# A change to a kernel

A Trainium2 kernel in raw Bass. Each change is traced through the code before it is run; then its result is given, and at the end why.

## The inputs

From the reference program:

~~~python
kernel_name = 'mk_gnn_ffn_d2_gnn_r16_7dde6c'
~~~

The reference program's inputs, by name, type and shape:

~~~text
x: float32 [3125, 256]
src: int32 [103125]
dst: int32 [103125]
edge_attr_8: float32 [103125, 8]
L0_gnn_W: float32 [256, 256]
L0_gnn_a_left: float32 [8, 32]
L0_gnn_a_right: float32 [8, 32]
L0_ffn_gate_w: float32 [256, 16]
L0_ffn_gate_b: float32 [16]
L0_ffn_w1: float32 [16, 256, 512]
L0_ffn_w2: float32 [16, 256, 512]
L0_ffn_w3: float32 [16, 512, 256]
L1_gnn_W1: float32 [256, 256]
L1_gnn_as1: float32 [256]
L1_gnn_ad1: float32 [256]
L1_gnn_b1: float32 [256]
L1_gnn_W2: float32 [256, 256]
L1_gnn_as2: float32 [256]
L1_gnn_ad2: float32 [256]
L1_gnn_b2: float32 [256]
L1_gnn_W3: float32 [256, 256]
L1_gnn_as3: float32 [256]
L1_gnn_ad3: float32 [256]
L1_gnn_b3: float32 [256]
L1_ffn_attention_mask: float32 [8, 1, 1, 256]
L1_ffn_wr: float32 [256, 1]
L1_ffn_br: float32 [1]
L1_ffn_w1: float32 [256, 1024]
L1_ffn_b1: float32 [1024]
L1_ffn_w2: float32 [1024, 256]
L1_ffn_b2: float32 [256]
~~~

## The kernel

This version passes the check below. Parts that the changes do not touch are left out, as marked.

~~~python
import numpy as np
import concourse.bass as bass
from concourse import mybir
from contextlib import ExitStack
F32 = mybir.dt.float32
BF16 = mybir.dt.bfloat16
I32 = mybir.dt.int32
ALU = mybir.AluOpType
ACT = mybir.ActivationFunctionType
AX = mybir.AxisListType
P = 128
N = 3125
D = 256
E = 103125
HEADS, CH = 8, 32
NB = -(-N // P)
NP = NB * P
DL = 16
SA, SC = 8, 392
NS = SA * SC
assert NS >= N and DL * SA == P
WIN = NP // DL
# ... lines 23 to 25 left out
ET = -(-E // P)
EC = -(-ET // P)
GROUP = 6
ECOL = ET + GROUP
SLOPE = 0.2
PAD = 4000.0
BIG = 1024.0
NEG = -1.0e30
WQ, WPQ = 2, WIN // 2
HG = P // CH
PASSES = HEADS // HG
FULL = N // P
PART = 5
NPART = NB // PART
EXTRA = N - FULL * P
# ... lines 41 to 52 left out
class Chain:
    def __init__(self, eng, sem, base=0):
        self.eng, self.sem, self.base, self.n = eng, sem, base, 0
    def __call__(self, ins):
        ins.then_inc(self.sem, 1)
        self.n += 1
        return ins
    def wait(self):
        self.eng.wait_ge(self.sem, self.base + self.n)
@phase
def edges_nodes_phase(nc, g, src, dst, x_in, w, a_l, a_r, hx, spare):
    with ExitStack() as ctx:
        sb = lambda n, s, d=F32: ctx.enter_context(nc.sbuf_tensor(n, s, d))
        sem = lambda n: new_semaphore(nc, g, n)
# ... lines 67 to 79 left out
        rows = sb("rows", [1, 4, WIN])
        zero = sb("zero_row", [1, WIN])
        psT = [ctx.enter_context(nc.psum_tensor(f"psT{i}", [P, 512], F32)) for i in range(2)]
        s_pad, s_in, s_ci, s_f, s_T, s_Tc, s_mm, s_mmd, s_mmb, s_v, s_w, s_wd, s_wr = (
            sem(n) for n in ("s_pad", "s_in", "s_ci", "s_f", "s_T", "s_Tc", "s_mm", "s_mmd", "s_mmb", "s_v",
                             "s_w", "s_wd", "s_wr"))
# ... lines 86 to 88 left out
        R = D + 2 * HEADS
# ... lines 90 to 97 left out
        st = sb("p0_st", [P, NB, 6])
        mv = sb("p0_mv", [P, NB, 2])
        rs = sb("p0_rs", [P, 2, NB])
        xT = sb("p0_xT", [P, 2, 2, P])
        wn = sb("p0_wn", [P, 2, D])
        wT = sb("p0_wT", [P, 2, D])
        A = sb("p0_A", [P, 2, 2 * HEADS])
        wx = sb("p0_wx", [P, 2, R])
        le = sb("p0_le", [P, HEADS * NB])
        lr = sb("p0_lr", [LR, 2, NL, P])
        psX = [ctx.enter_context(nc.psum_tensor(f"p0_x{i}", [P, 512], F32)) for i in range(2)]
        psH = [ctx.enter_context(nc.psum_tensor(f"p0_h{i}", [P, 512], F32)) for i in range(2)]
        psW = [ctx.enter_context(nc.psum_tensor(f"p0_w{i}", [P, 512], F32)) for i in range(2)]
        (s_xpad, s_st, s_mv, s_sq, s_rs, s_n, s_xT, s_xc, s_h, s_hc, s_wn, s_wT, s_wTc, s_z, s_a, s_wa, s_wx, s_le, s_l, s_lc,
         s_el) = (sem(f"p0_{n}") for n in ("s_xpad", "s_st", "s_mv", "s_sq", "s_rs", "s_n", "s_xT", "s_xc", "s_h", "s_hc",
                                           "s_wn", "s_wT", "s_wTc", "s_z", "s_a", "s_wa", "s_wx", "s_le", "s_l", "s_lc", "s_el"))
# ... lines 114 to 182 left out
                    nc.tensor.transpose(psT[n % 2][:, 0:r], ef[0:r, k, q, :], g["ident"][0:r, 0:r]).then_inc(s_T, 1)
# ... lines 184 to 186 left out
                    last = nc.tensor.transpose(psW[k][:, m * P:(m + 1) * P], wn[:, m, k * P:(k + 1) * P], g["ident"][:, :])
# ... lines 188 to 200 left out
                    last = nc.tensor.transpose(psX[b % 2][:, k * P:(k + 1) * P], x[:, b, k * P:(k + 1) * P], g["ident"][:, :])
# ... lines 202 to 217 left out
                nc.tensor.transpose(psW[j % 2][0:LR, 0:P], le[:, j * LR:(j + 1) * LR], g["ident"][:, :]).then_inc(s_l, 1)
# ... lines 219 to 276 left out
            def normalise(p):
                part = slice(p * PART, (p + 1) * PART)
                dve.wait_ge(s_x[p], 16 if p < NPART - 1 else 32)
                for b in range(p * PART, (p + 1) * PART):
                    cs(nc.vector.bn_stats(st[:, b, :], x[:, b, :]))
                cs.wait()
                for b in range(p * PART, (p + 1) * PART):
                    cs(nc.vector.bn_aggr(mv[:, b, :], st[:, b, :]))
                cs.wait()
                nc.vector.tensor_scalar(rs[:, 0, part], mv[:, part, 1], 1e-5, None, ALU.add).then_inc(s_mv, 1)
                dve.wait_ge(s_sq, p + 1)
                nc.vector.reciprocal(rs[:, 1, part], rs[:, 1, part]).then_inc(s_rs, 1)
                dve.wait_ge(s_rs, p + 1)
                for b in range(p * PART, (p + 1) * PART):
                    nc.vector.tensor_scalar(x[:, b, :], x[:, b, :], mv[:, b, 0:1], rs[:, 1, b:b + 1],
                                            ALU.subtract, ALU.mult).then_inc(s_n, 1)
# ... lines 293 to 368 left out
def adjacency_phase(nc, g, el, mask):
    with ExitStack() as ctx:
        sb = lambda n, s, d=F32: ctx.enter_context(nc.sbuf_tensor(n, s, d))
        sem = lambda n: new_semaphore(nc, g, n)
# ... lines 373 to 391 left out
        ps = [ctx.enter_context(nc.psum_tensor(f"cnt{i}", [P, 512], F32)) for i in range(4)]
        pm = [ctx.enter_context(nc.psum_tensor(f"maskrow{i}", [P, 512], F32)) for i in range(OUT)]
        s_k, s_c, s_st, s_oh, s_used, s_xst, s_xoh, s_xused, s_log, s_sum, s_maskD, s_maskA = (
            sem(n) for n in ("s_k", "s_c", "s_stage", "s_onehots", "s_used", "s_xstage", "s_xonehots", "s_xused",
                             "s_log", "s_summed", "s_mask_by_vector", "s_mask_by_scalar"))
# ... lines 397 to 424 left out
            nc.vector.tensor_scalar(minus[:, :], g["ident"][:, :], -1.0, None, ALU.mult).then_inc(s_k, 1)
            nc.vector.tensor_copy(identb[:, :], g["ident"][:, :]).then_inc(s_k, 1)
# ... lines 427 to 527 left out
        def _(act):
# ... lines 529 to 545 left out
            for w in range(WIN):
# ... lines 547 to 549 left out
                nc.scalar.activation(miss[:, w % ROWS, :], ps[w % 4][:, 0:SC], ACT.Relu, bias=b_neg[:, :],
                                     scale=NEG).then_inc(s_log, 1)
# ... lines 552 to 564 left out
        def _(sp):
            for j in range(ROWS):
                sp.sem_inc(s_out[j], 16)
            for w in range(WIN):
                s_copied, already = copied(w)
                sp.wait_ge(s_copied, already + (1 if by_vector(w) else OUT - 1))
# ... lines 571 to 579 stand in the diff
DROP_Q = 15
DROP_R = (N - L1_LOOPS) // DROP_Q
assert DROP_R * DROP_Q == N - L1_LOOPS and DROP_R <= P
@phase
def node_phase(nc, g, name, xt, x_in=None, y=None, y_in=None, x_out=None, xn_out=None, xn_store=None,
               gelu=False, layernorm=True, x_tile=None, gate=None, s_kept=None):
    with ExitStack() as ctx:
        sb = lambda n, s, d=F32: ctx.enter_context(nc.sbuf_tensor(f"{name}_{n}", s, d))
        sem = lambda n: new_semaphore(nc, g, f"{name}_{n}")
        ps = [ctx.enter_context(nc.psum_tensor(f"{name}_ps{i}", [P, 512], F32)) for i in range(4)]
        s_gelu, s_pad, s_sum, s_c, s_mv, s_sq, s_n, s_T, s_xt, s_out = (
            sem(n) for n in ("s_gelu", "s_pad", "s_sum", "s_c", "s_mv", "s_sq", "s_n", "s_T", "s_xt", "s_out"))
        s_in = [sem(f"s_in{i}") for i in range(NPART)]
        s_yin = [sem(f"s_yin{i}") for i in range(NPART)]
        if layernorm:
            x = x_tile if x_tile is not None else sb("x", [P, NB, D])
            xn = xn_out if xn_out is not None else sb("xn", [P, NB, D])
            st = sb("st", [P, NB, 6])
            mv = sb("mv", [P, NB, 2])
            rs = sb("rs", [P, 4, NB])
        else:
            xn = y
        if gate is not None:
            gate_dram, gw, logits = gate
# ... lines 604 to 635 left out
        def _(dve):
            c = Chain(dve, s_c)
            def add(p):
                part = slice(p * PART, (p + 1) * PART)
                dve.wait_ge(s_in[p], 16 if p < NPART - 1 else 32)
                if y is not None:
                    if y_in is not None:
                        dve.wait_ge(s_yin[p], 16)
                    if gelu:
                        dve.wait_ge(s_gelu, p + 1)
                    nc.vector.tensor_tensor(x[:, part, :], x[:, part, :], y[:, part, :], ALU.add).then_inc(s_sum, 1)
# ... lines 647 to 661 left out
            def normalise(p):
                part = slice(p * PART, (p + 1) * PART)
                dve.wait_ge(s_sq, p + 1)
                step(nc.vector.reciprocal(rs[:, 1, part], rs[:, 1, part]))
                for b in range(p * PART, (p + 1) * PART):
                    nc.vector.tensor_scalar(xn[:, b, :], x[:, b, :], mv[:, b, 0:1], rs[:, 1, b:b + 1],
                                            ALU.subtract, ALU.mult).then_inc(s_n, 1)
            if layernorm:
                nc.vector.memset(x[:, FULL, :], 0.0).then_inc(s_pad, 1)
                add(0)
# ... lines 672 to 682 stand in the diff
                    nc.vector.tensor_copy(xt[:, :, b * P:(b + 1) * P],
                                          ps[b % 4][:, 0:2 * P].rearrange("p (k n) -> p k n", k=2)).then_inc(s_xt, 1)
# ... lines 685 to 733 left out
def heads_phase(nc, g, hx, el, mask, y_dram):
    with ExitStack() as ctx:
        sb = lambda n, s, d=F32: ctx.enter_context(nc.sbuf_tensor(f"hd_{n}", s, d))
        sem = lambda n: new_semaphore(nc, g, f"hd_{n}")
# ... lines 738 to 743 left out
        spare = sb("spare", [1, 1])
# ... lines 745 to 752 left out
        s_lk, s_nm, s_ex, s_T, s_ev, s_mm, s_sum, s_rd, s_y, s_oT, s_yT, s_fold, s_lin, s_lexp, s_lone, s_lln, s_lneg, s_lout, s_lkept = (
            sem(n) for n in names)
# ... lines 755 to 832 left out
            nc.vector.tensor_reduce(fold[:, :], g["ident"][:, :].rearrange("p (j c) -> p c j", c=CH), AX.X,
                                    ALU.add).then_inc(s_fold, 1)
# ... lines 835 to 881 left out
        def _(pe):
# ... lines 883 to 892 left out
                    last = nc.tensor.transpose(psT[gi % 2][0:r, t * P:(t + 1) * P], sc[:, u % 3, c0:c0 + r], g["ident"][:, :])
# ... lines 894 to 920 left out
# ... lines 921 to 959 stand in the diff
                sp.dma_start(x[:, b:b + full, :],
                             x_in[b * P:(b + full) * P, :].rearrange("(b p) f -> p b f", p=P)).then_inc(s_in[p], 16)
                if full < PART:
                    sp.wait_ge(s_pad, 1)
                    sp.dma_start(x[0:EXTRA, FULL, :], x_in[FULL * P:N, :]).then_inc(s_in[p], 16)
# ... lines 965 to 967 left out
        def _(dve):
# ... lines 969 to 998 left out
            def normalise(b):
                nc.vector.tensor_scalar(x[:, b, :], x[:, b, :], mv[:, b, 0:1], rs[:, 1, b:b + 1],
                                        ALU.subtract, ALU.mult).then_inc(s_n, 1)
# ... lines 1002 to 1028 left out
            copy_h(NB - 1)
# ... lines 1030 to 1045 stand in the diff
            def second_root(group, n):
                act.wait_ge(s_mv, n)
                nc.scalar.activation(rs[:, 3, group], rs[:, 2, group], ACT.Sqrt, scale=float(D)).then_inc(s_sq, 1)
            def copy_x(b):
                act.wait_ge(s_xT, b + 1)
# ... lines 1051 to 1054 left out
            def copy_el(b):
                act.wait_ge(s_e, b + 1)
                w = min(P, NS - b * P)
                e = psE[b % 2][:, 0:w]
# ... lines 1059 to 1069 stand in the diff
                if b == first.stop - 1:
# ... lines 1071 to 1074 left out
            for b in range(NB - 3, NB):
# ... lines 1076 to 1097 stand in the diff
                    pe.wait_ge(s_xc, b - 1)
                for k in range(2):
                    last = nc.tensor.transpose(psX[b % 2][:, k * P:(k + 1) * P], x[:, b, k * P:(k + 1) * P], g["ident"][:, :])
                last.then_inc(s_xT, 1)
# ... lines 1102 to 1112 left out
                nc.tensor.matmul(psE[b % 2][:, 0:P], hx[:, b, D + 1:R1].broadcast_to([P, P]), g["ident"][:, :],
                                 start=True, stop=True).then_inc(s_e, 1)
            for b in range(NB + 2):
# ... lines 1116 to 1118 left out
                    project(b - 1)
# ... lines 1120 to 1126 stand in the diff
        sc = sb("scores", [P, 3, NS])
        pT = sb("probsT", [P, 2, 7 * P])
        yb = sb("y", [P, 2, D])
# ... lines 1130 to 1136 left out
        spare = sb("spare", [1, 1])
        psT = [ctx.enter_context(nc.psum_tensor(f"ly_psT{i}", [P, 1024], F32)) for i in range(2)]
        psO = [ctx.enter_context(nc.psum_tensor(f"ly_psO{i}", [P, 512], F32)) for i in range(2)]
        psX = ctx.enter_context(nc.psum_tensor("ly_psX", [P, 512], F32))
        psH = ctx.enter_context(nc.psum_tensor("ly_psH", [P, 512], F32))
        names = ("s_bias", "s_leaky", "s_nm", "s_has", "s_exp", "s_turned", "s_copied", "s_products", "s_sum", "s_rden",
                 "s_y", "s_gelu", "s_xT", "s_xc", "s_h", "s_hc", "s_e", "s_ec", "s_leaky_part", "s_nm_part")
# ... lines 1144 to 1149 stand in the diff
        EARLY = NB - 2
        @block.sync
        def _(sp):
            for l in range(LAYERS):
                sp.dma_start(bb[:, l, :], a[f"L1_gnn_b{l + 1}"].rearrange("(o n) -> o n", o=1).broadcast_to([P, D])).then_inc(s_bias, 16)
            for B in range(2, BLOCKS):
# ... lines 1156 to 1161 stand in the diff
                l, b, c = B // NB, B % NB, B % 3
# ... lines 1163 to 1170 left out
                nc.vector.tensor_tensor_reduce(out=sc[:, c, :], in0=sc[:, c, :], in1=mask[:, B % 2, :],
                                               scale=1.0, scalar=3.0e38, op0=ALU.add, op1=ALU.min,
# ... lines 1173 to 1227 left out
            def copy_el(B):
                l, b = B // NB, B % NB
                w = min(P, NS - b * P)
                dve.wait_ge(s_e, B + 1)
# ... lines 1232 to 1246 stand in the diff
                        first_maxima(l + 1, 0)
                    if following and b >= 1:
# ... lines 1249 to 1253 left out
                if following:
                    copy_el(B0 + NB - 2)
                    copy_x(B0 + NB - 1)
# ... lines 1257 to 1262 stand in the diff
                c = B % 3
# ... lines 1264 to 1269 left out
            def copy_out(B, gi):
# ... lines 1271 to 1274 left out
                w = TG[gi] * P
# ... lines 1276 to 1282 stand in the diff
                exps(B0, 0)
                exps(B0, 1)
                for b in range(NB):
                    for gi in range(4):
# ... lines 1287 to 1296 stand in the diff
                B, gi = n // 4, n % 4
# ... lines 1298 to 1304 left out
                    last = nc.tensor.transpose(psT[gi % 2][0:r, t * P:(t + 1) * P], sc[:, B % 3, c0:c0 + r], g["ident"][:, :])
# ... lines 1306 to 1323 left out
                    last = nc.tensor.transpose(psX[:, k * P:(k + 1) * P], yb[:, B % 2, k * P:(k + 1) * P], g["ident"][:, :])
# ... lines 1325 to 1333 left out
            def spread_el(B):
                l, b = B // NB, B % NB
                pe.wait_ge(s_hc, B + 1)
                if B:
# ... lines 1338 to 1343 stand in the diff
                transposes(B0 * 4)
                for b in range(NB):
                    for gi in range(4):
# ... lines 1347 to 1350 left out
                        if following and gi == 0 and b >= 2:
                            spread_el(B0 + b - 2)
                        if following and gi == 2 and b >= 1:
# ... lines 1354 to 1364 stand in the diff
HALF = CT * P // 2
assert NCH * CT == NB and HALF <= 512
HB = HID // P
NT = (2 * N + XE * (P - 1)) // P
# ... lines 1369 to 1375 stand in the diff
        gb = sb("gate_b", [P, XE])
        lg = sb("logits", [P, NB, XE])
# ... lines 1378 to 1388 left out
        before = sb("before", [P, P])
# ... lines 1390 to 1408 left out
        psv = ctx.enter_context(nc.psum_tensor("rt_ps_inverse", [P, 512], F32))
        back = sb("slot_source", [P, 3, NT])
# ... lines 1411 to 1416 stand in the diff
            sem(n) for n in ("s_in", "s_io", "s_c", "s_z", "s_e", "s_one", "s_hot", "s_rank", "s_zero", "s_clear",
                             "s_selectors", "s_inverse"))
        block = ctx.enter_context(nc.Block())
        rows = lambda b: P if b < FULL else EXTRA
        IOTAS = 9
        @block.sync
        def _(sp):
            sp.dma_start(gb[:, :], a["L0_ffn_gate_b"].rearrange("(o n) -> o n", o=1).broadcast_to([P, XE])).then_inc(s_in, 16)
            sp.wait_ge(s_zero, 1)
            for rows_ in spare:
                sp.dma_start(rows_[NP:NP + P, :], zero[:, :]).then_inc(s_clear, 16)
            sp.dma_start(dv[:, :], g["diag_dram"][L1_LOOPS:N].rearrange("(r q) -> r q", q=DROP_Q)).then_inc(s_din, 16)
# ... lines 1429 to 1434 stand in the diff
            sp.wait_ge(s_clear, 16 * len(spare))
# ... lines 1436 to 1454 left out
        def _(pe):
            pe.wait_ge(s_hot, 1)
            pe.wait_ge(s_io, IOTAS)
            for o, w in ((psw, before), (pst, ones)):
                nc.tensor.matmul(o[:, 0:FULL * XE], w[:, :], hot[:, 2, 0:FULL, :].rearrange("p b e -> p (b e)"),
                                 start=True, stop=True)
# ... lines 1461 to 1466 stand in the diff
                    r = rows(b)
# ... lines 1468 to 1471 left out
        @block.scalar
# ... lines 1473 to 1478 stand in the diff
            wide = lambda v: v.rearrange("p (b o) -> p b o", o=1).broadcast_to([P, NB, XE])
            blocks = lambda p: p[:, 0:NB * XE].rearrange("p (b e) -> p b e", b=NB)
# ... lines 1481 to 1551 left out
            step(nc.vector.tensor_scalar(back[:, 0, :], back[:, 0, :], -1.0, 1.0, ALU.mult, ALU.add))
# ... lines 1553 to 1559 stand in the diff
        x = tile("x", [P, NB, D])
        xn = tile("xn", [P, NB, D])
        logits = ctx.enter_context(nc.psum_tensor("rn_ps_logits", [P, 512], F32))
        with ExitStack() as first:
            xt = first.enter_context(nc.sbuf_tensor("xt1", [P, 2, NP], F32))
            y = first.enter_context(nc.sbuf_tensor("y1", [P, NB, D], F32))
# ... lines 1566 to 1572 stand in the diff
        sb = lambda n, s, d=F32: ctx.enter_context(nc.sbuf_tensor(f"moe_{n}", s, d))
        sem = lambda n: new_semaphore(nc, g, f"moe_{n}")
        WS = XE // 2
# ... lines 1576 to 1584 left out
        s_w = [sem(f"s_w12_{i}") for i in range(WS)]
        s_x = [sem(f"s_x{i}") for i in range(2)]
        s_st = sem("s_added")
        s_xt, s_xc, s_h1, s_h2, s_sil, s_hid, s_o, s_y = (
# ... lines 1589 to 1591 left out
        ident = g["ident"]
# ... lines 1593 to 1692 left out
MB = MH // P
# ... lines 1694 to 1700 stand in the diff
        w1 = sb("w1", [P, 2, MH])
# ... lines 1702 to 1709 stand in the diff
        low = sb("low", [P, P])
# ... lines 1711 to 1713 left out
        hid = sb("hidden", [P, 2, MB, CT * P])
# ... lines 1715 to 1741 stand in the diff
                sp.dma_start(out[b * P:(b + n) * P, :].rearrange("(b p) f -> p b f", p=P), res[:, b:b + n, :]).then_inc(s_st, 16)
            sp.dma_start(out[FULL * P:N, :], res[0:EXTRA, FULL, :]).then_inc(s_st, 16)
            sp.wait_ge(s_st, 16 * (NPART + 1))
        @block.gpsimd
# ... lines 1746 to 1761 stand in the diff
                for k in range(2):
                    last = nc.tensor.matmul(psw[c % 2][:, 0:WCOLS], wr[:, k:k + 1].broadcast_to([P, P]),
                                            xt[:, k, c * WCOLS:(c + 1) * WCOLS], start=k == 0, stop=k == 1)
                last.then_inc(s_w, 1)
# ... lines 1766 to 1790 left out
                    outputs(c - 1)
# ... lines 1792 to 1798 stand in the diff
                                     bias=br[:, :]).then_inc(s_row, 1)
            act.wait_ge(s_in, 64)
# ... lines 1801 to 1817 left out
            outputs(NCH - 1)
# ... lines 1819 to 1825 stand in the diff
                dve.wait_ge(s_row, ((b + 1) * P - 1) // WCOLS + 1)
                nc.vector.scalar_tensor_tensor(spread[:, b, :], row[:, b * P:(b + 1) * P], 1.0, g["ident"][:, :],
# ... lines 1828 to 1834 stand in the diff
                if b:
                    c(nc.vector.tensor_scalar(junk[:, 0:b * P], row[:, 0:b * P], mine, None, ALU.is_ge, ALU.add,
# ... lines 1837 to 1846 left out
                c.wait()
            for i in range(1, 4):
                c(nc.vector.tensor_tensor(cnt[:, 0, :], cnt[:, 0, :], cnt[:, i, :], ALU.add))
# ... lines 1850 to 1856 stand in the diff
                    dve.wait_ge(s_y2, o - 1)
                nc.vector.tensor_tensor(tmp[:, o % 2, :], ff[:, o, :], b2[:, :], ALU.add).then_inc(s_y1, 1)
                dve.wait_ge(s_y1, o + 1)
                nc.vector.scalar_tensor_tensor(res[:, o, :], tmp[:, o % 2, :], ws[:, o:o + 1], res[:, o, :],
                                               ALU.mult, ALU.add).then_inc(s_y2, 1)
def program(nc, a, out):
    g = {"semaphores": []}
    with ExitStack() as ctx:
        sb = lambda n, s, d=F32: ctx.enter_context(nc.sbuf_tensor(n, s, d))
        dram = lambda n, s: nc.dram_tensor(n, s, F32).ap()
# ... lines 1867 to 1869 left out
        g["el_dram"] = dram("el_dram", [HEADS, NP])
        g["el_slope_dram"] = dram("el_slope_dram", [HEADS, NP])
# ... lines 1872 to 1878 stand in the diff
            sbh = lambda n, sh: s.enter_context(nc.sbuf_tensor(n, sh, F32))
            hx = sbh("hx0", [P, NB, D + 2 * HEADS])
            el = sbh("el_heads", [P, HG, 2, NS])
            mask = sbh("mask_heads", [P, 2, NS])
            with ExitStack() as early:
# ... lines 1884 to 1890 left out
                adjacency_phase(nc, g, el, mask)
            heads_phase(nc, g, hx, el, mask, y_dram)
# ... lines 1893 to 1915 stand in the diff
# ... lines 1916 to 1929 left out
~~~

## The check

Each version is built for the chip and then run in the instruction-level simulator with its race detector on. The run must end, and the outputs must be finite and agree with the reference within bounds. A version can fail by a data race, a semaphore race, a deadlock, NaN or inf, wrong values, a read of memory that it has not written, or a refusal by the build. The simulator fills memory that was never written with NaN and refuses most reads of bytes that still belong to an earlier tile.

## Change 1, to the kernel above

~~~diff
--- before.py
+++ after.py
@@ -571,9 +571,6 @@
                 sp.dma_start(view[w], logc[:, w % ROWS, :]).then_inc(s_out[w % ROWS], 16)
             for j in range(ROWS):
                 sp.wait_ge(s_out[j], 16 * (WIN // ROWS) + 16)
-def load_nodes(eng, tile, rows, sem):
-    eng.dma_start(tile[:, 0:FULL, :], rows[0:FULL * P, :].rearrange("(b p) f -> p b f", p=P)).then_inc(sem, 16)
-    eng.dma_start(tile[0:N - FULL * P, FULL, :], rows[FULL * P:N, :]).then_inc(sem, 16)
 def store_nodes(eng, tile, rows, sem):
     eng.dma_start(rows[0:FULL * P, :].rearrange("(b p) f -> p b f", p=P), tile[:, 0:FULL, :]).then_inc(sem, 16)
     eng.dma_start(rows[FULL * P:N, :], tile[0:N - FULL * P, FULL, :]).then_inc(sem, 16)
@@ -672,11 +669,12 @@
                 for p in range(NPART):
                     stats(p)
                     deviation(p)
-                    if p:
-                        normalise(p - 1)
+                    if y_in is not None:
+                        normalise(p)
                     if p + 1 < NPART:
                         add(p + 1)
-                normalise(NPART - 1)
+                    if y_in is None:
+                        normalise(p)
             if not layernorm:
                 for b in range(NB):
                     dve.wait_ge(s_T, b + 1)
@@ -921,39 +919,28 @@
             transpose_sums(BLOCKS - 1)
 R1 = D + 2
 LAYERS = 3
+LAST_GROUPS = (5, 10, 15, 20, 23, NB)
 @phase
-def node_project_phase(nc, g, x_in, wx, hx, el, mask, a):
+def node_project_phase(nc, g, x_in, x, wx, hx, el, mask):
     with ExitStack() as ctx:
         sb = lambda n, s, d=F32: ctx.enter_context(nc.sbuf_tensor(f"np_{n}", s, d))
         sem = lambda n: new_semaphore(nc, g, f"np_{n}")
-        x = sb("x", [P, NB, D])
         st = sb("st", [P, NB, 6])
         mv = sb("mv", [P, NB, 2])
         rs = sb("rs", [P, 4, NB])
         xT = sb("xT", [P, 2, 2, P])
-        av = sb("a", [P, LAYERS, 2, 2])
-        wT = sb("wT", [P, 2, D])
         psX = [ctx.enter_context(nc.psum_tensor(f"np_x{i}", [P, 512], F32)) for i in range(2)]
         psH = [ctx.enter_context(nc.psum_tensor(f"np_h{i}", [P, 512], F32)) for i in range(2)]
-        psW = [ctx.enter_context(nc.psum_tensor(f"np_w{i}", [P, 512], F32)) for i in range(2)]
         psE = [ctx.enter_context(nc.psum_tensor(f"np_e{i}", [P, 512], F32)) for i in range(2)]
-        names = ("s_pad", "s_c", "s_mv", "s_sqrt", "s_n", "s_xT", "s_xc", "s_h", "s_hc", "s_e", "s_ec",
-                 "s_wT", "s_wTc", "s_wa", "s_wx")
-        (s_pad, s_c, s_mv, s_sq, s_n, s_xT, s_xc, s_h, s_hc, s_e, s_ec, s_wT, s_wTc, s_wa, s_wx) = (
+        names = ("s_pad", "s_c", "s_mv", "s_sqrt", "s_n", "s_xT", "s_xc", "s_h", "s_hc", "s_e", "s_ec")
+        (s_pad, s_c, s_mv, s_sq, s_n, s_xT, s_xc, s_h, s_hc, s_e, s_ec) = (
             sem(n) for n in names)
-        s_w = [sem(f"s_w{l}") for l in range(LAYERS)]
-        s_a = [sem(f"s_a{l}") for l in range(LAYERS)]
         s_in = [sem(f"s_in{i}") for i in range(NPART)]
         s_first_masks = sem("s_first_masks")
         block = ctx.enter_context(nc.Block())
         GROUPS = (slice(0, 2 * PART), slice(2 * PART, NB))
         @block.sync
         def _(sp):
-            for l in range(LAYERS):
-                sp.dma_start(wx[l][:, :, 0:D], a[f"L1_gnn_W{l + 1}"].rearrange("(k p) n -> p k n", p=P)).then_inc(s_w[l], 16)
-                for i, n in enumerate(("as", "ad")):
-                    sp.dma_start(av[:, l, :, i:i + 1], a[f"L1_gnn_{n}{l + 1}"].rearrange("(k p o) -> p k o", p=P, o=1),
-                                 allow_slow_non_contiguous=True).then_inc(s_a[l], 16)
             for p in range(NPART):
                 b = p * PART
                 full = min(PART, FULL - b)
@@ -1030,16 +1017,6 @@
             dve.wait_ge(s_first_masks, 32)
         @block.scalar
         def _(act):
-            def weights(l):
-                for k in range(2):
-                    act.wait_ge(s_wT, 2 * l + k + 1)
-                    if l:
-                        act.wait_ge(s_wa, 2 * l)
-                    nc.scalar.activation(wT[:, k, :], psW[k][:, 0:D], ACT.Copy).then_inc(s_wTc, 1)
-                for k in range(2):
-                    act.wait_ge(s_wa, 2 * l + k + 1)
-                    nc.scalar.activation(wx[l][:, k, D:D + 1], psW[k][:, D + 1:D + 2], ACT.Copy, scale=1.0 - SLOPE).then_inc(s_wx, 1)
-                    nc.scalar.activation(wx[l][:, k, D + 1:R1], psW[k][:, D:D + 1], ACT.Copy, scale=-1.0).then_inc(s_wx, 1)
             def root(group, n):
                 act.wait_ge(s_mv, n)
                 nc.scalar.activation(rs[:, 1, group], rs[:, 0, group], ACT.Sqrt).then_inc(s_sq, 1)
@@ -1059,11 +1036,8 @@
                 nc.scalar.activation(el[:, 0, b * P:b * P + w], e, ACT.Copy)
                 nc.scalar.activation(el[:, 1, b * P:b * P + w], e, ACT.Copy, scale=SLOPE).then_inc(s_ec, 1)
             first, second = GROUPS
-            weights(0)
-            weights(1)
             root(first, 1)
             second_root(first, 2)
-            weights(2)
             for b in range(NB):
                 if b == first.stop - 2:
                     root(second, 3)
@@ -1076,22 +1050,6 @@
                 copy_el(b)
         @block.tensor
         def _(pe):
-            for l in range(LAYERS):
-                pe.wait_ge(s_w[l], 16)
-                if l:
-                    pe.wait_ge(s_wx, 4 * l)
-                for k in range(2):
-                    for m in range(2):
-                        last = nc.tensor.transpose(psW[k][:, m * P:(m + 1) * P], wx[l][:, m, k * P:(k + 1) * P], g["ident"][:, :])
-                    last.then_inc(s_wT, 1)
-                pe.wait_ge(s_wTc, 2 * l + 2)
-                pe.wait_ge(s_a[l], 32)
-                for k in range(2):
-                    for m in range(2):
-                        last = nc.tensor.matmul(psW[k][:, D:D + 2], wT[:, m, k * P:(k + 1) * P], av[:, l, m, :],
-                                                start=m == 0, stop=m == 1)
-                    last.then_inc(s_wa, 1)
-            pe.wait_ge(s_wx, 4)
             def transpose_x(b):
                 pe.wait_ge(s_n, b + 1)
                 if b >= 2:
@@ -1120,7 +1078,7 @@
                 if b >= 2:
                     spread_el(b - 2)
 @phase
-def layers_phase(nc, g, wx, hx, el, mask, y_last, a):
+def layers_phase(nc, g, wx, hx, el, mask, y_last, x1, x, xt, wr, br, a):
     with ExitStack() as ctx:
         sb = lambda n, s, d=F32: ctx.enter_context(nc.sbuf_tensor(f"ly_{n}", s, d))
         sem = lambda n: new_semaphore(nc, g, f"ly_{n}")
@@ -1144,6 +1102,20 @@
         (s_bias, s_lk, s_nm, s_has, s_ex, s_T, s_ev, s_mm, s_sum, s_rd, s_y, s_g, s_xT, s_xc, s_h, s_hc, s_e, s_ec, s_lkp, s_nmp) = (
             sem(n) for n in names)
         s_mask = [sem(f"s_mask{i}") for i in range(2)]
+        st = sb("st", [P, NB, 6])
+        mv = sb("mv", [P, NB, 2])
+        rs = sb("rs", [P, 2, NB])
+        s_xpad, s_x1, s_c, s_add, s_mv, s_sq, s_n, s_nT, s_xt, s_wr = (
+            sem(n) for n in ("s_x1_padded", "s_x1", "s_c", "s_added", "s_variance", "s_deviation", "s_normalised",
+                             "s_normalised_T", "s_xt", "s_router_w"))
+        ends = [min(e, NB) for e in LAST_GROUPS]
+        group_of = lambda e: range(ends[ends.index(e) - 1] if e != ends[0] else 0, e)
+        turned, upto = [], 0
+        for b in range(NB):
+            ready = max([e for e in ends if e + 2 <= b], default=0)
+            turned.append(range(upto, min(upto + 2, ready)))
+            upto = turned[-1].stop if turned[-1] else upto
+        late = range(upto, NB)
         block = ctx.enter_context(nc.Block())
         halves = (slice(0, CUT), slice(CUT, NS))
         BLOCKS = LAYERS * NB
@@ -1156,6 +1128,14 @@
                 sp.wait_ge(s_nm, B - 1)
                 b = B % NB
                 sp.dma_start(mask[:, B % 2, :], g["mask_dram"][b * P:(b + 1) * P, :]).then_inc(s_mask[B % 2], 16)
+                if B == (LAYERS - 1) * NB + 1:
+                    sp.dma_start(wr[:, :], a["L1_ffn_wr"].rearrange("(k p) o -> p (k o)", p=P),
+                                 allow_slow_non_contiguous=True).then_inc(s_wr, 16)
+                    sp.dma_start(br[:, :], a["L1_ffn_br"].rearrange("(o n) -> o n", o=1).broadcast_to([P, 1])).then_inc(s_wr, 16)
+                    sp.wait_ge(s_xpad, 1)
+                    sp.dma_start(x[:, 0:FULL, :], x1[0:FULL * P, :].rearrange("(b p) f -> p b f", p=P)).then_inc(s_x1, 16)
+                    sp.dma_start(x[0:EXTRA, FULL, :], x1[FULL * P:N, :]).then_inc(s_x1, 16)
+            sp.wait_ge(s_wr, 32)
         @block.vector
         def _(dve):
             def maxima(B):
@@ -1232,15 +1212,60 @@
                 e = psX[:, 2 * P:2 * P + w]
                 nc.vector.tensor_copy(el[1 - l % 2][:, 0, b * P:b * P + w], e)
                 nc.vector.tensor_scalar(el[1 - l % 2][:, 1, b * P:b * P + w], e, SLOPE, None, ALU.mult).then_inc(s_ec, 1)
+            c = Chain(dve, s_c)
+            def add(b):
+                if b == 0:
+                    dve.wait_ge(s_x1, 32)
+                dve.wait_ge(s_g, (LAYERS - 1) * NB + b + 1)
+                nc.vector.tensor_tensor(x[:, b, :], x[:, b, :], y_last[:, b, :], ALU.add).then_inc(s_add, 1)
+                dve.wait_ge(s_add, b + 1)
+                c(nc.vector.bn_stats(st[:, b, :], x[:, b, :]))
+                c.wait()
+                c(nc.vector.bn_aggr(mv[:, b, :], st[:, b, :]))
+            def variance(group):
+                blocks = slice(group.start, group.stop)
+                c.wait()
+                nc.vector.tensor_scalar(rs[:, 0, blocks], mv[:, blocks, 1], 1e-5, None, ALU.add).then_inc(s_mv, 1)
+            def normalise(group, n):
+                blocks = slice(group.start, group.stop)
+                dve.wait_ge(s_sq, n)
+                c(nc.vector.reciprocal(rs[:, 1, blocks], rs[:, 1, blocks]))
+                c.wait()
+                for b in group:
+                    nc.vector.tensor_scalar(y_last[:, b, :], x[:, b, :], mv[:, b, 0:1], rs[:, 1, b:b + 1],
+                                            ALU.subtract, ALU.mult).then_inc(s_n, 1)
+            def sum_rows(group):
+                dve.wait_ge(s_n, group.stop)
+                for b in group:
+                    c(nc.vector.tensor_tensor(x[:, b, :], x[:, b, :], y_last[:, b, :], ALU.add))
+            def copy_turned(b):
+                dve.wait_ge(s_nT, b + 1)
+                nc.vector.tensor_copy(xt[:, :, b * P:(b + 1) * P],
+                                      (psX, psH)[b % 2][:, 0:2 * P].rearrange("p (k n) -> p k n", k=2)).then_inc(s_xt, 1)
+            def finish(b):
+                if b >= 1:
+                    add(b - 1)
+                if b in ends:
+                    variance(group_of(b))
+                if b - 1 in ends:
+                    e = b - 1
+                    normalise(group_of(e), ends.index(e) + 1)
+                    sum_rows(group_of(e))
+                for m in turned[b]:
+                    copy_turned(m)
             for l in range(LAYERS):
                 following = l < LAYERS - 1
                 B0 = l * NB
                 if l == 0:
                     maxima(B0)
                 maxima(B0 + 1)
+                if not following:
+                    nc.vector.memset(x[:, FULL, :], 0.0).then_inc(s_xpad, 1)
                 for b in range(NB):
                     if b + 2 < NB:
                         maxima(B0 + b + 2)
+                    if not following:
+                        finish(b)
                     if following and b >= 2:
                         copy_el(B0 + b - 2)
                     if following and b == NB - 1:
@@ -1257,6 +1282,17 @@
                     copy_h(B0 + NB - 1)
                     copy_el(B0 + NB - 1)
                     first_maxima(l + 1, 1)
+            add(NB - 1)
+            variance(group_of(NB))
+            if NB - 1 in ends:
+                normalise(group_of(NB - 1), len(ends) - 1)
+            normalise(group_of(NB), len(ends))
+            for m in late:
+                copy_turned(m)
+            if NB - 1 in ends:
+                sum_rows(group_of(NB - 1))
+            sum_rows(group_of(NB))
+            c.wait()
         @block.scalar
         def _(act):
             def exps(B, j):
@@ -1276,7 +1312,13 @@
                 nc.scalar.activation(pT[:, gi % 2, 0:w], psT[gi % 2][:, 0:w], ACT.Copy).then_inc(s_ev, 1)
             def gelu(B):
                 act.wait_ge(s_y, B + 1)
-                nc.scalar.activation(yb[:, B % 2, :], yb[:, B % 2, :], ACT.Gelu).then_inc(s_g, 1)
+                row = yb[:, B % 2, :] if B // NB < LAYERS - 1 else y_last[:, B % NB, :]
+                nc.scalar.activation(row, row, ACT.Gelu).then_inc(s_g, 1)
+            def root(e):
+                group = group_of(e)
+                blocks = slice(group.start, group.stop)
+                act.wait_ge(s_mv, ends.index(e) + 1)
+                nc.scalar.activation(rs[:, 1, blocks], rs[:, 0, blocks], ACT.Sqrt).then_inc(s_sq, 1)
             for l in range(LAYERS):
                 following = l < LAYERS - 1
                 B0 = l * NB
@@ -1287,10 +1329,12 @@
                         copy_out(B0 + b, gi)
                         if gi % 2 == 1 and b + 1 < NB:
                             exps(B0 + b + 1, gi // 2)
-                        if gi == 1 and following and b >= 1:
+                        if gi == 1 and b >= 1:
                             gelu(B0 + b - 1)
-                if following:
-                    gelu(B0 + NB - 1)
+                        if gi == 3 and not following and b in ends:
+                            root(b)
+                gelu(B0 + NB - 1)
+            root(NB)
         @block.tensor
         def _(pe):
             def transposes(n):
@@ -1338,6 +1382,15 @@
                     pe.wait_ge(s_ec, B)
                 nc.tensor.matmul(psX[:, 2 * P:3 * P], hx[1 - l % 2][:, b, D + 1:R1].broadcast_to([P, P]), g["ident"][:, :],
                                  start=True, stop=True).then_inc(s_e, 1)
+            def turn_back(m):
+                if m < 2:
+                    pe.wait_ge(s_ec, (LAYERS - 1) * NB)
+                else:
+                    pe.wait_ge(s_xt, m - 1)
+                pe.wait_ge(s_n, m + 1)
+                for k in range(2):
+                    last = nc.tensor.transpose((psX, psH)[m % 2][:, k * P:(k + 1) * P], y_last[:, m, k * P:(k + 1) * P], g["ident"][:, :])
+                last.then_inc(s_nT, 1)
             for l in range(LAYERS):
                 following = l < LAYERS - 1
                 B0 = l * NB
@@ -1354,11 +1407,16 @@
                             transpose_x(B0 + b - 1)
                         if following and gi == 3 and b >= 1:
                             project(B0 + b - 1)
+                    if not following:
+                        for m in turned[b]:
+                            turn_back(m)
                 if following:
                     spread_el(B0 + NB - 2)
                     transpose_x(B0 + NB - 1)
                     project(B0 + NB - 1)
                     spread_el(B0 + NB - 1)
+            for m in late:
+                turn_back(m)
 XE, HID = 16, 512
 CT = 5
 NCH = NB // CT
@@ -1369,7 +1427,7 @@
 assert NT % 2 == 0
 NPAIR = NT // 2
 @phase
-def router_phase(nc, g, ps, xn_rows, s_kept, n_kept, tok, wgt, tile_e, spare, w3, a):
+def router_phase(nc, g, ps, xn_rows, s_kept, n_kept, tok, wgt, tile_e, spare, w3, wx, a):
     with ExitStack() as ctx:
         sb = lambda n, s, d=F32: ctx.enter_context(nc.sbuf_tensor(f"rt_{n}", s, d))
         sem = lambda n: new_semaphore(nc, g, f"rt_{n}")
@@ -1411,6 +1469,12 @@
         dv = ctx.enter_context(nc.sbuf_tensor("rt_loops", [DROP_R, DROP_Q], F32))
         s_din, s_dout = sem("s_diagonal_in"), sem("s_diagonal_out")
         s_w3 = sem("s_w3")
+        av = sb("a", [P, LAYERS, 2, 2])
+        wT = sb("wT", [P, 2, D])
+        psW = [ctx.enter_context(nc.psum_tensor(f"rt_w{i}", [P, 512], F32)) for i in range(2)]
+        s_wT, s_wTc, s_wa, s_wx = (sem(n) for n in ("s_wT", "s_wTc", "s_wa", "s_wx"))
+        s_w = [sem(f"s_w{l}") for l in range(LAYERS)]
+        s_a = [sem(f"s_a{l}") for l in range(LAYERS)]
         psw = ctx.enter_context(nc.psum_tensor("rt_ps_within", [P, 512], F32))
         pst = ctx.enter_context(nc.psum_tensor("rt_ps_total", [P, 512], F32))
         s_in, s_io, s_c, s_z, s_e, s_one, s_hot, s_rank, s_zero, s_clear, s_sel, s_inv = (
@@ -1429,6 +1493,11 @@
             sp.wait_ge(s_din, 16)
             sp.dma_start(diagonal(g, L1_LOOPS, DROP_R, DROP_Q), dv[:, :].rearrange("p (q o) -> p q o", o=1),
                          allow_slow_non_contiguous=True).then_inc(s_dout, 16)
+            for l in range(LAYERS):
+                sp.dma_start(wx[l][:, :, 0:D], a[f"L1_gnn_W{l + 1}"].rearrange("(k p) n -> p k n", p=P)).then_inc(s_w[l], 16)
+                for i, n in enumerate(("as", "ad")):
+                    sp.dma_start(av[:, l, :, i:i + 1], a[f"L1_gnn_{n}{l + 1}"].rearrange("(k p o) -> p k o", p=P, o=1),
+                                 allow_slow_non_contiguous=True).then_inc(s_a[l], 16)
             for e in range(XE):
                 sp.dma_start(w3[:, e], a["L0_ffn_w3"][e, :, :].rearrange("(k p) n -> p k n", p=P)).then_inc(s_w3, 16)
             sp.wait_ge(s_kept, n_kept)
@@ -1461,6 +1530,21 @@
                 last = nc.tensor.matmul(o[:, FULL * XE:NB * XE], w[0:EXTRA, :], hot[0:EXTRA, 2, FULL, :],
                                         start=True, stop=True)
             last.then_inc(s_rank, 1)
+            for l in range(LAYERS):
+                pe.wait_ge(s_w[l], 16)
+                if l:
+                    pe.wait_ge(s_wx, 4 * l)
+                for k in range(2):
+                    for m in range(2):
+                        last = nc.tensor.transpose(psW[k][:, m * P:(m + 1) * P], wx[l][:, m, k * P:(k + 1) * P], g["ident"][:, :])
+                    last.then_inc(s_wT, 1)
+                pe.wait_ge(s_wTc, 2 * l + 2)
+                pe.wait_ge(s_a[l], 32)
+                for k in range(2):
+                    for m in range(2):
+                        last = nc.tensor.matmul(psW[k][:, D:D + 2], wT[:, m, k * P:(k + 1) * P], av[:, l, m, :],
+                                                start=m == 0, stop=m == 1)
+                    last.then_inc(s_wa, 1)
             for i in range(2):
                 pe.wait_ge(s_sel, i + 1)
                 for b in range(NB):
@@ -1473,6 +1557,18 @@
         def _(act):
             act.wait_ge(s_z, 1)
             nc.scalar.activation(lg[:, :, :], lg[:, :, :], ACT.Exp).then_inc(s_e, 1)
+            def weights(l):
+                for k in range(2):
+                    act.wait_ge(s_wT, 2 * l + k + 1)
+                    if l:
+                        act.wait_ge(s_wa, 2 * l)
+                    nc.scalar.activation(wT[:, k, :], psW[k][:, 0:D], ACT.Copy).then_inc(s_wTc, 1)
+                for k in range(2):
+                    act.wait_ge(s_wa, 2 * l + k + 1)
+                    nc.scalar.activation(wx[l][:, k, D:D + 1], psW[k][:, D + 1:D + 2], ACT.Copy, scale=1.0 - SLOPE).then_inc(s_wx, 1)
+                    nc.scalar.activation(wx[l][:, k, D + 1:R1], psW[k][:, D:D + 1], ACT.Copy, scale=-1.0).then_inc(s_wx, 1)
+            for l in range(LAYERS):
+                weights(l)
         @block.vector
         def _(dve):
             c = Chain(dve, s_c)
@@ -1553,7 +1649,7 @@
             step(nc.vector.scalar_tensor_tensor(tok[:, :], back[:, 0, :], dummy[:, :], back[:, 1, :], ALU.mult, ALU.add))
             step(nc.vector.tensor_copy(wgt[:, :], back[:, 2, :]))
 @phase
-def routed_nodes_phase(nc, g, x_in, y_dram, x1, xn1, tok, wgt, tile_e, w3, a):
+def routed_nodes_phase(nc, g, x_in, y_dram, x1, xn1, tok, wgt, tile_e, w3, wx, a):
     with ExitStack() as ctx:
         tile = lambda n, s: ctx.enter_context(nc.sbuf_tensor(f"rn_{n}", s, F32))
         s_stored = new_semaphore(nc, g, "rn_s_stored")
@@ -1566,7 +1662,7 @@
             gw = first.enter_context(nc.sbuf_tensor("gate_w", [P, 2, XE], F32))
             node_phase(nc, g, "n1", xt, x_in=x_in, y=y, y_in=y_dram, x_out=x1, xn_out=xn, xn_store=xn1, x_tile=x,
                        gate=(a["L0_ffn_gate_w"], gw, logits), s_kept=s_stored)
-        router_phase(nc, g, logits, xn, s_stored, 32 + 16 * NPART, tok, wgt, tile_e, (x1, xn1), w3, a)
+        router_phase(nc, g, logits, xn, s_stored, 32 + 16 * NPART, tok, wgt, tile_e, (x1, xn1), w3, wx, a)
 @phase
 def moe_phase(nc, g, tile_e, tok, wgt, xn_rows, x_rows, w3, a):
     with ExitStack() as ctx:
@@ -1694,7 +1790,7 @@
 KK = N // 2 - 1
 assert int(0.5 * N) - 1 == KK
 @phase
-def mod_phase(nc, g, xt, xn, ff, a, x3, out):
+def mod_phase(nc, g, xt, ff, res, wr, br, a, out):
     with ExitStack() as ctx:
         sb = lambda n, s, d=F32: ctx.enter_context(nc.sbuf_tensor(f"mod_{n}", s, d))
         sem = lambda n: new_semaphore(nc, g, f"mod_{n}")
@@ -1702,8 +1798,6 @@
         w2 = sb("w2", [P, MB, D])
         b1 = sb("b1", [P, MB])
         b2 = sb("b2", [P, D])
-        wr = sb("wr", [P, 2])
-        br = sb("br", [P, 1])
         wt = sb("weights", [P, NB])
         row = sb("weights_row", [P, NP])
         junk = sb("junk", [P, NP], BF16)
@@ -1715,27 +1809,22 @@
         spread = sb("spread", [P, NB, P])
         WCHUNKS = 8
         WCOLS = NP // WCHUNKS
-        res = sb("res", [P, NB, D])
         tmp = sb("tmp", [P, 2, D])
         ps1 = [ctx.enter_context(nc.psum_tensor(f"mod_h{i}", [P, 512], F32)) for i in range(4)]
         pso = [ctx.enter_context(nc.psum_tensor(f"mod_o{i}", [P, 512], F32)) for i in range(2)]
         psw = [ctx.enter_context(nc.psum_tensor(f"mod_psw{i}", [P, 512], F32)) for i in range(2)]
-        names = ("s_wr", "s_in", "s_k", "s_w", "s_wt", "s_row", "s_res", "s_sum", "s_h", "s_hid", "s_o", "s_ff", "s_c",
+        names = ("s_in", "s_k", "s_w", "s_wt", "s_row", "s_h", "s_hid", "s_o", "s_ff", "s_c",
                  "s_y1", "s_y2", "s_st")
-        (s_wr, s_in, s_k, s_w, s_wt, s_row, s_res, s_sum, s_h, s_hid, s_o, s_ff, s_c, s_y1, s_y2, s_st) = (
+        (s_in, s_k, s_w, s_wt, s_row, s_h, s_hid, s_o, s_ff, s_c, s_y1, s_y2, s_st) = (
             sem(n) for n in names)
         block = ctx.enter_context(nc.Block())
         line = lambda v, n: v.rearrange("(o n) -> o n", o=1).broadcast_to([P, n])
         @block.sync
         def _(sp):
-            sp.dma_start(wr[:, :], a["L1_ffn_wr"].rearrange("(k p) o -> p (k o)", p=P), allow_slow_non_contiguous=True).then_inc(s_wr, 16)
-            sp.dma_start(br[:, :], line(a["L1_ffn_br"], 1)).then_inc(s_wr, 16)
             sp.dma_start(w1[:, :, :], a["L1_ffn_w1"].rearrange("(k p) n -> p k n", p=P)).then_inc(s_in, 16)
             sp.dma_start(b1[:, :], a["L1_ffn_b1"].rearrange("(m p) -> p m", p=P), allow_slow_non_contiguous=True).then_inc(s_in, 16)
             sp.dma_start(w2[:, :, :], a["L1_ffn_w2"].rearrange("(k p) n -> p k n", p=P)).then_inc(s_in, 16)
             sp.dma_start(b2[:, :], line(a["L1_ffn_b2"], D)).then_inc(s_in, 16)
-            sp.wait_ge(s_k, 3)
-            load_nodes(sp, res, x3, s_res)
             for p in range(NPART):
                 b, n = p * PART, min(PART, FULL - p * PART)
                 sp.wait_ge(s_y2, (p + 1) * PART)
@@ -1746,16 +1835,13 @@
         def _(pool):
             nc.gpsimd.memset(low[:, :], 1.0).then_inc(s_k, 1)
             nc.gpsimd.memset(up[:, :], 1.0).then_inc(s_k, 1)
-            pool.wait_ge(s_k, 3)
+            pool.wait_ge(s_k, 2)
             nc.gpsimd.affine_select(out=low[:, :], in_=low[:, :], compare_op=ALU.is_gt, fill=0.0, base=0,
                                     pattern=[[-1, P]], channel_multiplier=1).then_inc(s_k, 1)
             nc.gpsimd.affine_select(out=up[:, :], in_=up[:, :], compare_op=ALU.is_ge, fill=0.0, base=0,
                                     pattern=[[1, P]], channel_multiplier=-1).then_inc(s_k, 1)
-            pool.wait_ge(s_res, 32)
-            nc.gpsimd.tensor_tensor(res[:, :, :], res[:, :, :], xn[:, :, :], ALU.add).then_inc(s_sum, 1)
         @block.tensor
         def _(pe):
-            pe.wait_ge(s_wr, 32)
             for c in range(WCHUNKS):
                 if c >= 2:
                     pe.wait_ge(s_row, c - 1)
@@ -1792,7 +1878,6 @@
             outputs(NCH - 1)
         @block.scalar
         def _(act):
-            act.wait_ge(s_wr, 32)
             for c in range(WCHUNKS):
                 act.wait_ge(s_w, c + 1)
                 nc.scalar.activation(row[:, c * WCOLS:(c + 1) * WCOLS], psw[c % 2][:, 0:WCOLS], ACT.Identity,
@@ -1819,7 +1904,6 @@
         @block.vector
         def _(dve):
             c = Chain(dve, s_c)
-            nc.vector.memset(res[:, FULL, :], 0.0).then_inc(s_k, 1)
             c(nc.vector.memset(cnt[:, :, :], 0.0))
             c.wait()
             for b in range(NB):
@@ -1828,7 +1912,7 @@
                                                ALU.mult, ALU.mult, accum_out=wt[:, b:b + 1]).then_inc(s_wt, 1)
             dve.wait_ge(s_wt, NB)
             dve.wait_ge(s_row, WCHUNKS)
-            dve.wait_ge(s_k, 5)
+            dve.wait_ge(s_k, 4)
             dve.wait_ge(s_in, 64)
             for b in range(NB):
                 mine = wt[:, b:b + 1]
@@ -1850,7 +1934,6 @@
                 c.wait()
             c(nc.vector.scalar_tensor_tensor(ws[:, :], cnt[:, 0, :], float(KK), wt[:, :], ALU.is_lt, ALU.mult))
             c.wait()
-            dve.wait_ge(s_sum, 1)
             for o in range(NB):
                 dve.wait_ge(s_ff, o + 1)
                 if o >= 2:
@@ -1872,7 +1955,6 @@
         g["diag_dram"] = dram("diag_dram", [N])
         x1 = dram("x1", [NP + P, D])
         xn1 = dram("xn1_dram", [NP + P, D])
-        x3 = dram("x3", [N, D])
         g["ident"] = sb("ident", [P, P])
         y_dram = dram("y_dram", [NP, D])
         with ExitStack() as s:
@@ -1893,23 +1975,24 @@
         tok = sb("slot_token", [P, NT], I32)
         wgt = sb("slot_gate", [P, NT])
         tile_e = sb("tile_expert", [1, NT], I32)
+        wx = [sb(f"wx_{l}", [P, 2, R1]) for l in range(LAYERS)]
         with nc.sbuf_tensor("moe_w3", [P, XE, HB, D], F32) as w3:
-            routed_nodes_phase(nc, g, a["x"], y_dram, x1, xn1, tok, wgt, tile_e, w3, a)
+            routed_nodes_phase(nc, g, a["x"], y_dram, x1, xn1, tok, wgt, tile_e, w3, wx, a)
             moe_phase(nc, g, tile_e, tok, wgt, xn1, x1, w3, a)
         hxb = sb("hx_b", [P, NB, R1])
         y = hxb[:, :, 0:D]
+        x = sb("x3", [P, NB, D])
+        xt = sb("xt", [P, 2, NP])
+        wr = sb("wr", [P, 2])
+        br = sb("br", [P, 1])
         with ExitStack() as s:
             sbl = lambda n, sh: s.enter_context(nc.sbuf_tensor(n, sh, F32))
             hxa = sbl("hx_a", [P, NB, R1])
-            el = [sbl(f"el_{i}", [P, 2, NS]) for i in range(2)]
-            wx = [sbl(f"wx_{l}", [P, 2, R1]) for l in range(LAYERS)]
+            el = [sbl("el_0", [P, 2, NS]), x[:, :, :].rearrange("p b d -> p (b d)")[:, 0:2 * NS].rearrange("p (i n) -> p i n", i=2)]
             mask = sbl("ly_mask", [P, 2, NS])
-            node_project_phase(nc, g, x1, wx, hxa, el[0], mask, a)
-            layers_phase(nc, g, wx, (hxa, hxb), el, mask, y, a)
-        xt = sb("xt", [P, 2, NP])
-        xn = sb("xn3", [P, NB, D])
-        node_phase(nc, g, "n3", xt, x_in=x1, y=y, gelu=True, x_out=x3, xn_out=xn)
-        mod_phase(nc, g, xt, xn, y, a, x3, out)
+            node_project_phase(nc, g, x1, x, wx, hxa, el[0], mask)
+            layers_phase(nc, g, wx, (hxa, hxb), el, mask, y, x1, x, xt, wr, br, a)
+        mod_phase(nc, g, xt, y, x, wr, br, a, out)
 _INS = ["x", "src", "dst", "L0_gnn_W", "L0_gnn_a_left", "L0_gnn_a_right", "L0_ffn_gate_w", "L0_ffn_gate_b", "L0_ffn_w1",
         "L0_ffn_w2", "L0_ffn_w3", "L1_gnn_W1", "L1_gnn_as1", "L1_gnn_ad1", "L1_gnn_b1", "L1_gnn_W2", "L1_gnn_as2",
         "L1_gnn_ad2", "L1_gnn_b2", "L1_gnn_W3", "L1_gnn_as3", "L1_gnn_ad3", "L1_gnn_b3", "L1_ffn_wr", "L1_ffn_br",
~~~

### Trace

1. The diff, hunk by hunk.
- `load_nodes` is removed.
- `node_phase`: `normalise(p)` runs before `add(p + 1)` if `y_in` is given, otherwise after it.
- `node_project_phase`: weight preparation, `av`, `wT`, `psW` and their semaphores leave; `x` becomes a parameter.
- `layers_phase`: gains `st`, `mv`, `rs`, ten semaphores, `LAST_GROUPS`, loads of `wr`, `br` and `x`, and Gelu, add, layernorm and transposes of the last layer through `psX`/`psH`.
- `router_phase`: gains the weight preparation with `av`, `wT`, two `psW` banks and `s_w`, `s_a`, `s_wT`, `s_wTc`, `s_wa`, `s_wx`.
- `mod_phase`: loses its `res`, `wr`, `br` tiles and the Pool add; the `s_k` thresholds fall.
- `program`: `wx`, `x3`, `xt`, `wr`, `br` move outward; `el[1]` becomes a view of `x`.

2. `node_phase`. The one remaining printed call passes `y_in=y_dram`. Each trip is stats, deviation, `normalise(p)`, `add(p+1)`. `normalise` waits `s_sq >= p + 1`, which rests on `deviation(p)`, already issued. At p=4 no add follows and all five parts are normalised. The engine stalls more, but the printed waits keep their meaning.

3. Does `el[1]` fit in `x`? NS = 8·392 = 3136, so 2·NS = 6272 elements; `x` has 25·256 = 6400. Layer 0 writes `el[1 - 0]`, which layer 1 reads; layer 1 writes `el[0]`, which layer 2 reads. So `x` is free once block 49's maxima are finished. Node projection uses `x` for its own rows and writes only `el[0]`, in an earlier phase.

4. Can the memset or the load hit a live `el[1]`? The memset of `x[:, FULL, :]` covers elements 6144 to 6399, part of the slope row. It follows `maxima(50)` (as `first_maxima`) and `maxima(51)` on VectorE. The loads are issued at B=51 after `sp.wait_ge(s_nm, 50)`, so blocks 0 to 49 have their maxima. `sp.wait_ge(s_xpad, 1)` also orders the 53-row DMA after the memset. The waits inside `maxima` are left out; the semaphore `s_nm` gates the large write.

5. Does `s_xpad` block the queue for ever? The mask for block 51 is issued before that wait. VectorE needs only masks 50 and 51 to reach the memset. Mask 52 is needed afterwards, by `maxima(B0 + 2)`. No cycle.

6. Group schedule. `ends` is 5, 10, 15, 20, 23, 25. `turned[7]` = 0,1; `[8]` = 2,3; `[9]` = 4; `[12]` = 5,6; `[17]` = 10,11; `[22]` = 15,16; `[23]` = 17,18; `[24]` = 19; `late` = 20..24. Every block is transposed once, in order. Block 0 needs `s_n >= 1`, signalled in `finish(6)`; block 15 needs group 15..19, normalised in `finish(21)`. Good.

7. Deadlock between the three engines? `finish(5)` runs `add(4)`, waiting `s_g >= 55`. ScalarE issues `gelu(54)` in trip 5 after gi 1, then `root(5)` after gi 3; `variance` comes from the same `finish(5)`. `finish(6)` waits `s_sq >= 1`, already due. `finish(7)` waits `s_nT` from the end of TensorE's trip 7. TensorE needs ScalarE's copies and exponentials for blocks 7 and 8; the maxima of block 8 came in VectorE trip 6. For following layers the printed order already puts `project(B0 + b - 1)` at gi 3. At trip 23, `variance` precedes `copy_turned(17)`, so `root(23)` is satisfied. The tail: `add(24)` waits 75 Gelus, 25+25+25 supplied; `root(NB)` gives `s_sq` = 6; `turn_back(20)` waits `s_xt >= 19`, and trip 24 leaves 20. No cycle in printed lines.

8. PSUM. `turn_back(m)` for m<2 waits `s_ec >= 50`. VectorE's last `copy_el(49)` follows `copy_h(49)` on its queue, and `spread_el` waited on `s_hc`. Later m waits `s_xt >= m - 1`, meaning block m-2, the last user of that bank. The Trainium skill (PSUM) makes an overlap of two engines on one bank and quadrant an error; here reads of `psX` and writes of `psH` are in different banks.

9. VectorE read-after-write. The skill's VectorE page says its pipeline drain does not make this safe without a semaphore. `s_add` separates add from `bn_stats`; `c.wait()` separates stats, aggregate, variance and reciprocal; `s_sq` returns the root; `s_n` separates `normalise` from `sum_rows`. `y_last` is overwritten only after Gelu and add, and TensorE reads it after `s_n`. The final `x` is sum plus normalised, as `res` was. Padding rows of `x` are zero.

10. Router weights. Trip l: transposes give `s_wT` 2l+1, 2l+2; ScalarE copies give `s_wTc` 2l+2; matmuls give `s_wa`; four `s_wx` per layer release the next trip's `psW`. ScalarE has no later router work. Banks printed: logits, `psv`, `psW`×2, `psw`, `pst` = 6 of 8; lines 1390 to 1408 may hold more and are left out. `R1` and `LAYERS` are defined above the router.

11. `mod_phase`. Pool gives `s_k` 2, waits 2, then reaches 4; VectorE waits 4. `wr` and `br` were confirmed by `sp.wait_ge(s_wr, 32)`. `xt` has all 25 blocks. `ff` may overwrite `y`, since nothing printed reads the normalised rows there any more.

12. SBUF in `layers_phase`, bytes per partition: ident 512; `tok`, `wgt`, `tile_e` 768 (NT = 64); `wx` 6192; `hx_b` 25800; `x3` 25600; `xt` 25600; `wr`, `br` 12; `hx_a` 25800; `el_0` 25088; mask 25088; scores 37632; `pT` 7168; `yb` 2048; `st`, `mv`, `rs` 1000. Sum 208308. `bb`, by its use, adds 3072: 211380. The skill gives about 208 KiB usable. That leaves about 1,450 bytes for lines 1130 to 1136, which must hold the transposed-row tile of `copy_x` (1024 bytes single, 2048 double) and small statistics. A single tile fits, a double one does not. The declaration is left out, so this remains open.

13. Other space: `moe_phase` gains 6192 bytes of `wx`, total not formable; `mod_phase` shrinks, since `xn` and its separate `res` are gone.

14. Weighing. All printed orders, counts and values close. The riskiest new access is the load of `x` over `el[1]`, closed by `sp.wait_ge(s_nm, B - 1)` at B=51 with `s_xpad`. The one live danger is a build refusal for space in `layers_phase`, which printed lines do not establish. The forecast is a pass, with that reservation.

Verdict before the run: it passes the check (chance of passing: 66 in 100).

### Result

The version passed the check. It also gave the right result on a Trainium2 chip.

## Why change 1 passed

A near version failed with a data race:

~~~text
PsumBankConflict: PSUM bank conflict (core 0): DVE READ(ly_psX) and the earlier PE WRITE(ly_psX) both use PSUM bank 6, partitions 0-31, and nothing orders them: the earlier instruction is PE instruction #16785 and engine DVE is only synchronized with PE instructions through #16757.
Prior Instruction I-50639 :  PE Matmult out=[dt.float32@ly_psX_set+384:[[512, 128], [1, 128]]] in=[dt.float32@ident_set:[[128, 128], [1, 128]], dt.float32@hx_b_set+644:[[6450, 128], [1, 128]]] start_tensor_calc=True stop_tensor_calc=True is_transpose=True tile_size=(128, 128) tile_position=(0, 0)  update:S[ly_s_normalised_T]++1
[cut]
~~~

From that version to this one (the hunks that bear on the fault; 5 others are left out):

~~~diff
--- before.py
+++ after.py
@@ -1241,5 +1242,5 @@
                 dve.wait_ge(s_nT, b + 1)
                 nc.vector.tensor_copy(xt[:, :, b * P:(b + 1) * P],
-                                      (psX, psH)[b % 2][:, b // 2 % 2 * 2 * P:(b // 2 % 2 + 1) * 2 * P].rearrange("p (k n) -> p k n", k=2)).then_inc(s_xt, 1)
+                                      (psX, psH)[b % 2][:, 0:2 * P].rearrange("p (k n) -> p k n", k=2)).then_inc(s_xt, 1)
             def finish(b):
                 if b >= 1:
@@ -1384,12 +1384,11 @@
                                  start=True, stop=True).then_inc(s_e, 1)
             def turn_back(m):
-                if m < 4:
+                if m < 2:
                     pe.wait_ge(s_ec, (LAYERS - 1) * NB)
                 else:
-                    pe.wait_ge(s_xt, m - 3)
+                    pe.wait_ge(s_xt, m - 1)
                 pe.wait_ge(s_n, m + 1)
                 for k in range(2):
-                    at = m // 2 % 2 * 2 * P + k * P
-                    last = nc.tensor.transpose((psX, psH)[m % 2][:, at:at + P], y_last[:, m, k * P:(k + 1) * P], g["ident"][:, :])
+                    last = nc.tensor.transpose((psX, psH)[m % 2][:, k * P:(k + 1) * P], y_last[:, m, k * P:(k + 1) * P], g["ident"][:, :])
                 last.then_inc(s_nT, 1)
             for l in range(LAYERS):
~~~

The likeliest breaking point is the reuse of `psX` and `psH` for the last layer's transposes. TensorE writes block m and VectorE copies it out; even m share `psX`, odd m share `psH`. The line that keeps this right is `pe.wait_ge(s_xt, m - 1)` for m >= 2: it means `copy_turned(m - 2)`, the last reader of that bank, has finished. For m < 2, `pe.wait_ge(s_ec, (LAYERS - 1) * NB)` covers the layer before.

The near version packed two blocks into each bank in separate 256-column halves and waited only `s_xt >= m - 3`, with no `s_xt` wait for m < 4. Its message names a write at `ly_psX_set+384` from `hx_b_set+644`. Since 644 = 2·258 + 128, that is block 2, k = 1, in the second half. The VectorE read is not named beyond `ly_psX`; it is likely `copy_turned(0)`, which waits only for block 0's `s_nT`. The bytes are disjoint but the bank is shared.

The rule is in the message ("both use PSUM bank 6 ... nothing orders them") and in the Trainium skill's PSUM page: guard by bank × quadrant, not by address. That page measured such overlaps on trn2 as `PSUM_COLLISION`. The near version on a chip: not run.

The trace in hindsight. The forecast was right. Step 8 decided it: `s_xt >= m - 1`, "the last user of that bank". Its counts hold, as do step 6's groups (`late` 20..24), step 7's 55 and 75, and step 12's 208308 and 211380 bytes.

Step 9 is false in "Padding rows of `x` are zero": that holds after the memset only, because `add(NB - 1)` then adds `y_last` on all 128 partitions. It does no harm to the stored rows of the final `x` themselves, since the store takes `res[0:EXTRA, FULL, :]`, 53 rows.

Steps 4, 10 and 12 rested partly on left-out lines: the body of `maxima`, the remaining router tiles, and the transposed-row tile. The pass settles that space and banks suffice, step 13's included, and that no deadlock occurs.

To carry over. When TensorE and VectorE hand blocks through reused PSUM tiles, find for each write the last reader of the same bank, not of the same columns, and check that the wait count reaches that reader. Splitting one bank into column halves, on the same quadrants, does not make a deeper buffer.
